# Causal masking of the attention scores moved from a mask matmul to threshold rows in the contraction plus a Pool select on the diagonal probability tiles

A Trainium2 kernel in raw Bass, reviewed for correctness before it was run.

## The reference

~~~python
import numpy as np
import jax
import jax.numpy as jnp
def _softmax(x, axis=-1):
    return jax.nn.softmax(x, axis=axis)
def _gelu(x):
    return jax.nn.gelu(x, approximate=True)
def _silu(x):
    return jax.nn.silu(x)
def _sigmoid(x):
    return jax.nn.sigmoid(x)
def _layernorm(x, axis=-1, eps=1e-05):
    m = jnp.mean(x, axis=axis, keepdims=True)
    v = jnp.var(x, axis=axis, keepdims=True)
    return (x - m) / jnp.sqrt(v + eps)
def _scatter_add(tgt, idx, src, axis=0):
    return tgt.at[idx].add(src)
def _segment_sum(src, seg, n):
    return jax.ops.segment_sum(src, seg, n)
kernel_name = 'mk_seq_postln_d1_jaxref_r8_3449e5'
def setup_inputs(seed: int=0):
    np.random.seed(seed)
    _w = jnp.asarray
    def _L0_attn_setup():
        import jax, jax.numpy as jnp
        import numpy as np
        import math
        N_EMBD = 256
        N_HEAD = 16
        RATIO_KV = 4
        N_HEAD_KV = N_HEAD // RATIO_KV
        HEAD_DIM = N_EMBD // N_HEAD
        def alibi_slopes(n_heads):
            def pow2_slopes(n):
                start = 2 ** (-2 ** (-(math.log2(n) - 3)))
                return [start * start ** i for i in range(n)]
            if math.log2(n_heads).is_integer():
                return jnp.array(pow2_slopes(n_heads), dtype=jnp.float32)
            cp2 = 2 ** math.floor(math.log2(n_heads))
            base = pow2_slopes(cp2)
            if n_heads <= 2 * cp2:
                s = base + base[0::2]
            else:
                s = base + base[0::2] + base[1::2]
            return jnp.array(s[:n_heads], dtype=jnp.float32)
        key = jax.random.key(seed)
        ks = jax.random.split(key, 5)
        B, T = (4, 256)
        scale = 1.0 / math.sqrt(N_EMBD)
        x = jax.random.normal(ks[0], (B, T, N_EMBD), dtype=jnp.float32)
        Wq = jax.random.normal(ks[1], (N_EMBD, N_EMBD), dtype=jnp.float32) * scale
        Wk = jax.random.normal(ks[2], (N_EMBD, N_HEAD_KV * HEAD_DIM), dtype=jnp.float32) * scale
        Wv = jax.random.normal(ks[3], (N_EMBD, N_HEAD_KV * HEAD_DIM), dtype=jnp.float32) * scale
        Wo = jax.random.normal(ks[4], (N_EMBD, N_EMBD), dtype=jnp.float32) * scale
        return {'x': x, 'Wq': Wq, 'Wk': Wk, 'Wv': Wv, 'Wo': Wo}
    _L0_attn_in = _L0_attn_setup()
    def _L0_ffn_setup():
        import jax, jax.numpy as jnp
        import numpy as np
        E, H, I = (8, 256, 512)
        TOP_K = 1
        B, S = (1, 256)
        key = jax.random.key(seed)
        ks = jax.random.split(key, 7)
        std = 0.02
        return {'hidden_states': jax.random.normal(ks[0], (B, S, H), dtype=jnp.float32), 'router_w': jax.random.normal(ks[1], (E, H), dtype=jnp.float32) * std, 'gate_up_proj': jax.random.normal(ks[2], (E, H, 2 * I), dtype=jnp.float32) * std, 'down_proj': jax.random.normal(ks[3], (E, I, H), dtype=jnp.float32) * std, 'shared_gate_w': jax.random.normal(ks[4], (H, I), dtype=jnp.float32) * std, 'shared_up_w': jax.random.normal(ks[5], (H, I), dtype=jnp.float32) * std, 'shared_down_w': jax.random.normal(ks[6], (I, H), dtype=jnp.float32) * std}
    _L0_ffn_in = _L0_ffn_setup()
    _d = {'L0_attn_x': _L0_attn_in['x'], 'L0_attn_Wq': _L0_attn_in['Wq'], 'L0_attn_Wk': _L0_attn_in['Wk'], 'L0_attn_Wv': _L0_attn_in['Wv'], 'L0_attn_Wo': _L0_attn_in['Wo'], 'L0_ffn_router_w': _L0_ffn_in['router_w'], 'L0_ffn_gate_up_proj': _L0_ffn_in['gate_up_proj'], 'L0_ffn_down_proj': _L0_ffn_in['down_proj'], 'L0_ffn_shared_gate_w': _L0_ffn_in['shared_gate_w'], 'L0_ffn_shared_up_w': _L0_ffn_in['shared_up_w'], 'L0_ffn_shared_down_w': _L0_ffn_in['shared_down_w']}
    _x0 = _d['L0_attn_x']
    _d['L0_attn_x'] = jax.random.normal(jax.random.fold_in(jax.random.key(seed), 1), (2, 1024, 256), dtype=_x0.dtype)
    del _x0
    return _d
def reference(L0_attn_x, L0_attn_Wq, L0_attn_Wk, L0_attn_Wv, L0_attn_Wo, L0_ffn_router_w, L0_ffn_gate_up_proj, L0_ffn_down_proj, L0_ffn_shared_gate_w, L0_ffn_shared_up_w, L0_ffn_shared_down_w):
    def _L0_attn_ref(x, Wq, Wk, Wv, Wo):
        import jax, jax.numpy as jnp
        import numpy as np
        import math
        N_EMBD = 256
        N_HEAD = 16
        RATIO_KV = 4
        N_HEAD_KV = N_HEAD // RATIO_KV
        HEAD_DIM = N_EMBD // N_HEAD
        def alibi_slopes(n_heads):
            def pow2_slopes(n):
                start = 2 ** (-2 ** (-(math.log2(n) - 3)))
                return [start * start ** i for i in range(n)]
            if math.log2(n_heads).is_integer():
                return jnp.array(pow2_slopes(n_heads), dtype=jnp.float32)
            cp2 = 2 ** math.floor(math.log2(n_heads))
            base = pow2_slopes(cp2)
            if n_heads <= 2 * cp2:
                s = base + base[0::2]
            else:
                s = base + base[0::2] + base[1::2]
            return jnp.array(s[:n_heads], dtype=jnp.float32)
        B, T, C = x.shape
        rep = N_HEAD // N_HEAD_KV
        q = (x @ Wq).reshape(B, T, N_HEAD, HEAD_DIM).transpose(0, 2, 1, 3)
        k = (x @ Wk).reshape(B, T, N_HEAD_KV, HEAD_DIM).transpose(0, 2, 1, 3)
        v = (x @ Wv).reshape(B, T, N_HEAD_KV, HEAD_DIM).transpose(0, 2, 1, 3)
        k = jnp.repeat(k, rep, axis=1)
        v = jnp.repeat(v, rep, axis=1)
        scale = 1.0 / math.sqrt(HEAD_DIM)
        att = jnp.einsum('bhqd,bhkd->bhqk', q, k) * scale
        slopes = alibi_slopes(N_HEAD)
        pos = jnp.arange(T)
        rel = pos[None, :] - pos[:, None]
        alibi = slopes[:, None, None] * rel[None, :, :].astype(jnp.float32)
        alibi = jnp.repeat(alibi, rep, axis=0)[:N_HEAD]
        att = att + alibi[None]
        causal = jnp.triu(jnp.full((T, T), -jnp.inf, dtype=jnp.float32), k=1)
        att = att + causal[None, None]
        att = jax.nn.softmax(att.astype(jnp.float32), axis=-1).astype(q.dtype)
        y = jnp.einsum('bhqk,bhkd->bhqd', att, v)
        y = y.transpose(0, 2, 1, 3).reshape(B, T, C)
        return y @ Wo
    def _L0_ffn_ref(hidden_states, router_w, gate_up_proj, down_proj, shared_gate_w, shared_up_w, shared_down_w):
        import jax, jax.numpy as jnp
        import numpy as np
        E, H, I = (8, 256, 512)
        TOP_K = 1
        B, S = (1, 256)
        orig_shape = hidden_states.shape
        x = hidden_states.reshape(-1, H)
        T = x.shape[0]
        logits = x @ router_w.T
        top_vals, top_idx = jax.lax.top_k(logits, TOP_K)
        scores = jnp.full_like(logits, -jnp.inf)
        scores = scores.at[jnp.arange(T)[:, None], top_idx].set(top_vals)
        scores = jax.nn.sigmoid(scores.astype(jnp.float32)).astype(logits.dtype)
        xr = x[None, :, :] * scores.T[:, :, None]
        gate_up = jnp.einsum('eth,ehf->etf', xr, gate_up_proj)
        gate, up = jnp.split(gate_up, 2, axis=-1)
        routed = jnp.einsum('etf,efh->eth', up * jax.nn.silu(gate), down_proj)
        routed_sum = routed.sum(axis=0)
        shared = jax.nn.silu(x @ shared_gate_w) * (x @ shared_up_w) @ shared_down_w
        return (shared + routed_sum).reshape(orig_shape)
    x = L0_attn_x
    x = _layernorm(x + _L0_attn_ref(x, L0_attn_Wq, L0_attn_Wk, L0_attn_Wv, L0_attn_Wo), axis=-1)
    x = _layernorm(x + _L0_ffn_ref(x, L0_ffn_router_w, L0_ffn_gate_up_proj, L0_ffn_down_proj, L0_ffn_shared_gate_w, L0_ffn_shared_up_w, L0_ffn_shared_down_w), axis=-1)
    return x
_drawn_inputs = setup_inputs
def setup_inputs(seed=0):
    import zlib
    import numpy as np
    out = dict(_drawn_inputs(seed))
    spreads = {}
    factors = {'L0_ffn_router_w': 6.582,
     'L0_ffn_gate_up_proj': 6.186,
     'L0_ffn_down_proj': 6.175,
     'L0_ffn_shared_gate_w': 8.0,
     'L0_ffn_shared_up_w': 8.0,
     'L0_ffn_shared_down_w': 8.0}
    for name, (base, spread) in spreads.items():
        noise = np.random.default_rng([zlib.crc32(name.encode()), seed]).standard_normal(out[name].shape)
        drawn = base * np.exp(spread * noise) if base else spread * noise
        out[name] = jnp.asarray(drawn.astype(out[name].dtype))
    for name, factor in factors.items():
        out[name] = (out[name] * factor).astype(out[name].dtype)
    return out
~~~

## The kernel before

This version passed the check below.

Parts that the change does not touch are left out, as marked.

~~~python
import concourse.bass as bass
from concourse import mybir
from contextlib import ExitStack
F32 = mybir.dt.float32
BF16 = mybir.dt.bfloat16
I32 = mybir.dt.int32
ALU = mybir.AluOpType
ACT = mybir.ActivationFunctionType
AX = mybir.AxisListType
P = 128
B, T, C = 2, 1024, 256
NTOK = B * T
NH, NG, D = 16, 4, 16
HG = NH // NG
NU = B * NG
E, H, I = 8, 256, 512
KC = C // P
NT = NTOK // P
CH = 512
NCH = NTOK // CH
TPC = CH // P
FC = I // P
NQ = T // P
M_ROWS, AL_ROWS = 3, 4
ROW0 = M_ROWS + AL_ROWS
Q_PART = (0, 0, 0, 1, 1, 2)
K_PART = (0, 1, 2, 0, 1, 0)
K_RUNS = ((0, 3), (3, 2), (5, 1))
KROWS = ROW0 + D * len(Q_PART)
SCALE = float(D) ** -0.5
EPS = 1e-5
MT = NTOK // P + E - 1
NZ = 4
VW = D + 1
VP = 32
STEP = 3
LOOPS = (NU - 2) // STEP
assert LOOPS * STEP == NU - 2
CF_ID, CF_SEL, CF_IOTA, CF_LE, CF_THR = 0, 128, 256, 264, 328
CF_J = CF_THR + NT
CF_TOK = CF_J + MT
CF_N = CF_TOK + NT
CB_ID, CB_MQK, CB_MKQ, CB_TRI, CB_ONE = 0, 128, 256, 768, 896
CB_N = 1024
def row_max_tiles():
    tiles = []
    for qi in range(NQ):
        w = min(qi + 1, 4) * P
        heads = [[0, 1, 2, 3]] if qi == 0 else [[0, 1], [2], [3]] if qi == 1 else [[h] for h in range(HG)]
        tiles += [(qi, hs[0], len(hs), 0, w, False) for hs in heads]
        if qi >= 4:
            w = (qi - 3) * P
            per = max(1, 4 * P // w) if w != 3 * P else 1
            tiles += [(qi, h, per, 4 * P, w, True) for h in range(0, HG, per)]
    return tiles
def prob_group(s):
    tiles = []
    for j in range(4):
        if s <= j:
            tiles.append((j, 0, j, s, s == 0, s == j))
        else:
            qi, i, at = NQ - 1 - j, s - j - 1, NQ - 2 - 2 * j
            kb = i if i < at else qi if i == at else i - 1
            tiles.append((j, 1, qi, kb, i == 0, s == GROUPS - 1))
    return tiles
def first_tiles(n):
    lots, i = len(JOBS) - FIRST_A, n - FIRST_A
    return range(i * (NA - 1) // lots, (i + 1) * (NA - 1) // lots)
JOBS = [(c, k) for c in (0, 1) for k in (0, 2)] + [(0, 1), (1, 1)] + [(c, k) for c in (2, 3) for k in (0, 2)] + [
    (2, 1), (3, 1)]
NJ = len(JOBS)
UNIT0_JOBS = 4
FIRST_A = 8
A_TILES = row_max_tiles()
NA = len(A_TILES) + 1
GROUPS = 9
SB = 3
LEAD, AHEAD = 2, 14
LONG, SHORT = "SMSMSMWMSM", "SMSMSMWMS"
ORDER = (SHORT, LONG) * 4 + (SHORT,)
assert NA % 2 == 0 and GROUPS % STEP == 0 and sum(o.count("M") for o in ORDER) == NA
def max_index(u, t, last=False):
    if t == NA - 1:
        return u * NA + NA - 1 if last else (u + 1) * NA + LEAD - 1
    if isinstance(u, int) and u == 0:
        return t
    return u * NA + (t - 1 if t < LEAD else t)
def max_stream(u):
    own = [(u, t) for t in range(NA - 1)]
    if u == 0:
        return own
    return own[:LEAD] + [(u - 1, NA - 1)] + own[LEAD:] + ([(u, NA - 1)] if u == NU - 1 else [])
def layer(nc, x_d, xT_d, wq_d, wk_d, wv_d, wo_d, rt_d, gu_d, dn_d, sg_d, su_d, sd_d, cf_d, cb_d, al_d, one_d, zero_d,
          out_d):
    with ExitStack() as ctx:
        def sb(name, shape, dt=F32):
            return ctx.enter_context(nc.sbuf_tensor(name, shape, dt))
        def sem(name):
            return ctx.enter_context(nc.semaphore(name))
        qparts_d = nc.dram_tensor("qparts", [3, NU * HG * D, T], BF16, kind="Internal").ap()
        kparts_d = nc.dram_tensor("kparts", [3, NU * D, T], BF16, kind="Internal").ap()
        yT_d = nc.dram_tensor("yT", [2, 4, VP, B * NH, P], F32, kind="Internal").ap()
        rden_d = nc.dram_tensor("rden", [B, 2, 4, NH, P], F32, kind="Internal").ap()
        xs_d = nc.dram_tensor("xs", [MT * P, C + 1], F32, kind="Internal").ap()
        acc_d = nc.dram_tensor("acc", [NTOK + NZ, C], F32, kind="Internal").ap()
        ps = ctx.enter_context(nc.psum_tensor("ps", [P, 8, 512], F32))
        wgu = sb("wgu", [P, E * KC * 2 * I])
        qk_or_dn = sb("qk_or_dn", [P, E * FC * H])
        qk16 = qk_or_dn[:, :].bitcast(BF16)
        Q6 = [qk16[:, i * HG * T:(i + 1) * HG * T].rearrange("p (h t) -> p h t", h=HG) for i in range(STEP)]
        k_at = STEP * HG * T
        K6 = [qk16[:, k_at + i * T:k_at + (i + 1) * T] for i in range(STEP)]
        wdn = qk_or_dn
        wsg = sb("wsg", [P, KC, I])
        wsu = sb("wsu", [P, KC, I])
        wsd = sb("wsd", [P, FC, H])
        x_all = sb("x_all", [P, NT, C])
        probs = sb("probs", [P, 3 * 4, 512])
        pr2 = probs[:, :, :].rearrange("p a b -> p (a b)")
        xTc = pr2[:, 0:NCH * KC * CH].rearrange("p (c k t) -> p c k t", c=NCH, k=KC)
        x1T = pr2[:, 0:KC * NTOK].rearrange("p (k t) -> p k t", k=KC)
        rows = sb("rows", [P, NT, C + 1])
        V_all = sb("V_all", [P, NU, NQ, VW])
        Vs = sb("Vs", [P, STEP, NQ, VP])
        yU = sb("yU", [P, 2, 512])
        wq = yU[:, 0, :].rearrange("p (k n) -> p k n", k=KC)
        wkv = yU[:, 1, 0:KC * P].rearrange("p (k n) -> p k n", k=KC)
        wo = sb("wo", [P, KC, C])
        rt = sb("rt", [P, KC, E])
        cf = sb("cf", [P, CF_N])
        cb = sb("cb", [P, CB_N], BF16)
        tmp = sb("tmp", [P, 4096 + 2 * (C + 1)])
        t16 = tmp[:, 0:3 * 3 * CH // 2].bitcast(BF16)
# ... lines 134 to 147 left out
        z = [rows[:, i, 0:C] for i in range(NZ)]
        mx0 = sb("mx0", [P, HG, NQ])
        mx1 = sb("mx1", [P, HG, 4])
        mrest = sb("mrest", [P, HG * NQ])
        mparts = sb("mparts", [P, 3, HG * NQ], BF16)
        mrow = sb("mrow", [3 * HG * NQ, P], BF16)
        credit = sb("credit", [1, 8])
        bst = sb("bst", [P, NT, 6])
# ... lines 156 to 171 left out
        slotf = sb("slotf", [P, NT])
        slot = sb("slot", [P, NT], I32)
        after = sb("after", [P, MT, E])
        etf = sb("etf", [P, MT])
        et = sb("et", [P, MT], I32)
        tok = sb("tok", [P, MT], I32)
        zst = [sb(f"zst{i}", [P, 6]) for i in range(NZ)]
        zmv = [sb(f"zmv{i}", [P, 2]) for i in range(NZ)]
        zrs = [sb(f"zrs{i}", [P, 1]) for i in range(NZ)]
        idf = cf[:, CF_ID:CF_ID + P]
        sel = cf[0:NH, CF_SEL:CF_SEL + P]
        def hidden_part(c, f):
            return hT0 if f == 0 and c % 2 else hT[:, f, :]
        id16 = cb[:, CB_ID:CB_ID + P]
        mask_qk = cb[:, CB_MQK:CB_MQK + P]
        mask_kq = cb[:, CB_MKQ:CB_MKQ + HG * P]
        tri = cb[:, CB_TRI:CB_TRI + P]
        ones = cb[:, CB_ONE:CB_ONE + P]
        s_wq, s_w0, s_x, s_wo, s_wsh, s_wgu, s_wdn = (
            sem(n) for n in ("s_wq", "s_w0", "s_x", "s_wo", "s_wsh", "s_wgu", "s_wdn"))
        s_xT = [sem(f"s_xT{i}") for i in range(NCH)]
        s_prj, s_ph, s_pr, s_pm, s_pl, s_vT, s_vps, s_vev = (
            sem(n) for n in ("s_prj", "s_ph", "s_pr", "s_pm", "s_pl", "s_vT", "s_vps", "s_vev"))
        s_pw = [sem(f"s_pw{i}") for i in range(3)]
        s_one, s_seen = sem("s_one"), sem("s_seen")
        s_qk = [sem(f"s_qk{i}") for i in range(STEP)]
        s_vinit, s_vs = sem("s_vinit"), sem("s_vs")
        s_aps, s_amax, s_split, s_mparts, s_mrow = (
            sem(n) for n in ("s_aps", "s_amax", "s_split", "s_mparts", "s_mrow"))
        s_st, s_exp, s_pv, s_yev = (sem(n) for n in ("s_st", "s_exp", "s_pv", "s_yev"))
        s_yst = [sem(f"s_yst{i}") for i in range(2)]
        s_den, s_rd, s_rds = sem("s_den"), sem("s_rd"), sem("s_rds")
        s_ch = [sem(f"s_ch{i}") for i in range(NCH)]
        s_rb, s_yn, s_op, s_res, s_bn, s_rstd, s_x1, s_tp, s_x1T, s_lg = (
            sem(n) for n in ("s_rb", "s_yn", "s_op", "s_res", "s_bn", "s_rstd", "s_x1", "s_tp", "s_x1T", "s_lg"))
        s_half = sem("s_half")
        s_zero, s_zf = sem("s_zero"), sem("s_zf")
        s_rt, s_oh, s_rank, s_ez, s_score, s_slot, s_xsc = (
            sem(n) for n in ("s_rt", "s_oh", "s_rank", "s_ez", "s_score", "s_slot", "s_xsc"))
        s_sc = sem("s_sc")
        s_g, s_u, s_sg, s_h, s_dn, s_acc = (sem(n) for n in ("s_g", "s_u", "s_sg", "s_h", "s_dn", "s_acc"))
        s_xs = [sem(f"s_xs{i}") for i in range(2)]
        s_et, s_ete, s_eg, s_eu, s_es, s_eh, s_eht, s_ehe, s_ed = (
            sem(n) for n in ("s_et", "s_ete", "s_eg", "s_eu", "s_es", "s_eh", "s_eht", "s_ehe", "s_ed"))
        s_accd, s_tok = (sem(n) for n in ("s_accd", "s_tok"))
        s_zin = [sem(f"s_zin{i}") for i in range(NZ)]
        s_z, s_zst, s_zmv, s_zrs, s_fin = (sem(n) for n in ("s_z", "s_zst", "s_zmv", "s_zrs", "s_fin"))
        s_out = [sem(f"s_out{i}") for i in range(NZ)]
        S_QK = 16 * (2 + len(Q_PART) + len(K_RUNS))
        def a_bank(u, t):
            if u == 0 and t < NA - 1:
                return t % 3
            return (0, 1, 7)[max_index(u, t, u == NU - 1) % 3]
        block = ctx.enter_context(nc.Block())
        @block.sync
        def _(sp):
            def wait_for(sem, value):
                sp.wait_ge(sem, value)
                sp.sem_inc(s_seen, 1)
            def load_unit(u, i):
# ... lines 232 to 234 left out
            def load_unit_head(u, i):
                sp.dma_start(Q6[i][0:M_ROWS, :, :].rearrange("p h t -> p (h t)"), zero_d).then_inc(s_qk[i], 16)
                sp.dma_start(K6[i][M_ROWS:ROW0, :], al_d[bass.ds(u * AL_ROWS, AL_ROWS), :]).then_inc(s_qk[i], 16)
            def load_unit_q(u, i):
                for s, part in enumerate(Q_PART):
                    r = ROW0 + s * D
                    sp.dma_start(Q6[i][r:r + D, :, :], qparts_d[part, bass.ds(u * HG * D, HG * D), :]
                                 .rearrange("(h d) t -> d h t", h=HG)).then_inc(s_qk[i], 16)
            def load_unit_k(u, i):
                for s, n in K_RUNS:
                    r = ROW0 + s * D
                    sp.dma_start(K6[i][r:r + n * D, :], kparts_d[0:n, bass.ds(u * D, D), :]).then_inc(s_qk[i], 16)
            def store_y(u, bank):
                wait_for(s_yev, u * 2 + (bank + 1 + 2))
                sp.dma_start(yT_d[bank].rearrange("j d h t -> (j d) h t")[:, bass.ds(u * HG, HG), :],
                             yU[:, bank, :].rearrange("p (h t) -> p h t", h=HG)).then_inc(s_yst[bank], 16)
            def max_rows(u, i, last=False):
                sp.wait_ge(s_amax, max_index(u, NA - 1, last) + 1)
                n = HG * NQ
                for p in range(3):
                    sp.dma_start(Q6[i][p:p + 1, :, :].rearrange("o h t -> o (h t)")
                                 .rearrange("o (a b) -> o a b", a=n),
                                 mrow[p * n:(p + 1) * n, :]).then_inc(s_mrow, 16)
# ... lines 258 to 273 left out
            def load_rden(c):
                sp.dma_start(rdc[c % 2].rearrange("h (j t) -> h j t", j=TPC),
                             rden_d[c // 2, c % 2].rearrange("j h t -> h j t")).then_inc(s_ch[c], 16)
            def step(u, k, last=False, more=True):
                if more:
                    sp.wait_ge(s_pv, u * GROUPS + 3)
                    load_unit(u + 2, (k + 2) % STEP)
                store_y(u, 0)
                if not last:
                    max_rows(u + 1, (k + 1) % STEP, isinstance(u, int) and u == NU - 2)
                store_y(u, 1)
            def load_x(c):
                sp.dma_start(xTc[:, c], xT_d[:, c * CH:(c + 1) * CH].rearrange("(k p) t -> p k t", p=P)
                             ).then_inc(s_xT[c], 16)
            load_x(0)
            sp.dma_start(wq, wq_d.rearrange("(k p) n -> p k n", p=P)).then_inc(s_wq, 16)
            sp.dma_start(wkv[:, :, 0:NG * D], wk_d.rearrange("(k p) n -> p k n", p=P)).then_inc(s_w0, 16)
            sp.dma_start(wkv[:, :, NG * D:P], wv_d.rearrange("(k p) n -> p k n", p=P)).then_inc(s_w0, 16)
            load_x(1)
            sp.dma_start(cf[:], cf_d).then_inc(s_w0, 16)
            sp.dma_start(cb[:], cb_d).then_inc(s_w0, 16)
            load_x(2)
            load_x(3)
            for i in range(STEP):
                sp.dma_start(Q6[i][M_ROWS:ROW0, :, :].rearrange("p h t -> p (h t)"), one_d).then_inc(s_one, 16)
                sp.dma_start(K6[i][0:M_ROWS, :], one_d[0:M_ROWS, 0:T]).then_inc(s_one, 16)
            for n in range(NJ):
                sp.wait_ge(s_pl, n + 1)
                c, k = JOBS[n]
                b, col = c // 2, (c % 2) * CH
                if k < 2:
                    r, m, dst = b * NH * D + k * P, P, qparts_d
                else:
                    r, m, dst = b * NG * D, NG * D, kparts_d
                sp.dma_start(dst[:, r:r + m, col:col + CH].rearrange("a r t -> r a t"),
                             parts0[n % 3][0:m, :, :]).then_inc(s_pw[n % 3], 16)
                if n == UNIT0_JOBS:
                    for i in range(3):
                        sp.wait_ge(s_pw[i], 16 * ((UNIT0_JOBS + 2 - i) // 3))
                    load_unit_head(0, 0)
                    load_unit_k(0, 0)
                if n == UNIT0_JOBS + 1:
# ... lines 316 to 323 left out
            max_rows(0, 0)
            with sp.Fori(0, LOOPS, 1) as it:
                for k in range(STEP):
                    step(it * STEP + k, k)
            for u in range(LOOPS * STEP, NU):
                step(u, u % STEP, last=(u == NU - 1), more=False)
                if u == NU - 2:
                    load_den(0)
                    store_rden(0)
# ... lines 333 to 335 left out
            for i in range(2):
                sp.wait_ge(s_yst[i], 16 * (NU + 1))
            load_den(1)
            load_yT(2)
# ... lines 340 to 346 left out
            for e in range(E):
                sp.dma_start(wdn[:, e * FC * H:(e + 1) * FC * H].rearrange("p (f n) -> p f n", f=FC),
                             dn_d[e].rearrange("(f p) n -> p f n", p=P)).then_inc(s_wdn, 16)
            def load_tile(j, k):
                sp.dma_start(xs[k], xs_d[bass.ds(j * P, P), :]).then_inc(s_xs[k], 16)
# ... lines 352 to 368 left out
        def _(pe):
            pe.wait_ge(s_wq, 16)
            def job(n):
# ... lines 372 to 380 left out
                mm.then_inc(s_prj, 1)
            def values(c):
                pe.wait_ge(s_vT, c + 1)
                if c >= 1:
                    pe.wait_ge(s_vev, c)
                for t in range(TPC):
                    mm = pe.transpose(ps[:, 3, t * NG * D:(t + 1) * NG * D], vT[:, t * P:(t + 1) * P],
                                      cf[NG * D:P, CF_ID + NG * D:CF_ID + P])
                mm.then_inc(s_vps, 1)
            def max_tile(u, k, t):
                bank = a_bank(u, t)
                i = max_index(u, t, u == NU - 1)
                if i >= 3:
                    pe.wait_ge(s_amax, i - 2)
                if t == NA - 1:
                    pe.wait_ge(s_mparts, u + 1)
                    pe.transpose(ps[0:3 * HG * NQ, bank, 0:P // 2].bitcast(BF16),
                                 mparts[:, :, :].rearrange("p a b -> p (a b)"), id16).then_inc(s_aps, 1)
                    return
                qi, h0, nh, k0, w, _ = A_TILES[t]
                diag = qi * P - k0
                for i in range(nh):
                    q = Q6[k][0:KROWS, h0 + i, qi * P:(qi + 1) * P]
                    o = ps[:, bank, i * w:(i + 1) * w]
                    masked = diag < w
                    mm = pe.matmul(o, q, K6[k][0:KROWS, k0:k0 + w], start=True, stop=not masked)
                    if masked:
                        mm = pe.matmul(o[:, diag:diag + P], id16, mask_qk, start=False, stop=True)
                mm.then_inc(s_aps, 1)
            def score(u, s, p):
                k, i = u % STEP, u * (4 * GROUPS) + 4 * s + p
                _, _, qi, kb, _, _ = prob_group(s)[p]
                if s == 0 and p == 0:
                    pe.wait_ge(s_mrow, u * 48 + 48)
                    pe.wait_ge(s_vs, u + 1)
                pe.wait_ge(s_exp, i + 1)
                o = ps[:, 4 + i % SB, :]
                if kb == qi:
                    pe.matmul(o, id16, mask_kq, start=True, stop=False)
                pe.matmul(o, K6[k][0:KROWS, kb * P:(kb + 1) * P], Q6[k][0:KROWS, :, qi * P:(qi + 1) * P],
                          start=kb != qi, stop=True).then_inc(s_st, 1)
            def weigh(u, s):
                pe.wait_ge(s_exp, u * (4 * GROUPS) + 4 * s + 4 + SB)
                if s <= 1:
                    pe.wait_ge(s_yev, u * 2 + s + 1)
                for j, bank, _, kb, begins, ends in prob_group(s):
                    mm = pe.matmul(ps[32 * j:32 * j + VP, 2 + bank, :], Vs[:, u % STEP, kb, :],
                                   probs[:, 4 * (s % 3) + j, :], start=begins, stop=ends, skip_group_check=True)
                mm.then_inc(s_pv, 1)
            def some(todo, n):
                for v, t in todo[:n]:
                    if t == 0:
                        pe.wait_ge(s_qk[v % STEP], S_QK * (v // STEP + 1))
                    max_tile(v, v % STEP, t)
                del todo[:n]
            def step(u):
                todo = max_stream(u + 1)[AHEAD:] if u + 1 < NU else []
                if u + 2 < NU:
                    todo += max_stream(u + 2)[:AHEAD]
                for s in range(1, GROUPS + 1):
                    at = 0
                    for c in ORDER[s - 1]:
                        if c == "M":
                            some(todo, 1)
                        elif c == "W":
                            weigh(u, s - 1)
                        elif s < GROUPS or u + 1 < NU:
                            score(u + s // GROUPS, s % GROUPS, at)
                            at += 1
                assert not todo
            for n in range(NJ):
                if n == 1:
                    pe.wait_ge(s_w0, 16 * 4)
                job(n)
                if n and JOBS[n - 1][1] == 2:
                    values(JOBS[n - 1][0])
                if n == FIRST_A + 1:
                    pe.wait_ge(s_one, 32 * STEP)
                    pe.wait_ge(s_qk[0], S_QK)
                if n > FIRST_A:
                    for t in first_tiles(n - 1):
                        max_tile(0, 0, t)
            for t in first_tiles(NJ - 1):
                max_tile(0, 0, t)
            some(max_stream(1)[:AHEAD], AHEAD)
            for p in range(4):
                score(0, 0, p)
            for u in range(NU):
                step(u)
            def spread(c):
                pe.wait_ge(s_ch[c], 16 * (KC * TPC + 1))
                if c >= 2:
                    pe.wait_ge(s_yn, c - 1)
                pe.matmul(ps[:, c % 2, :], sel, rdc[c % 2], start=True, stop=True).then_inc(s_rb, 1)
            def project(c):
                pe.wait_ge(s_yn, c + 1)
                for t in range(TPC):
                    n = c * TPC + t
                    at = TPC - 1 - t if c % 2 else t
                    if n >= 2:
                        pe.wait_ge(s_res, n - 1)
                    for kc in range(KC):
                        mm = pe.matmul(ps[:, 2 + n % 2, 0:C], yTc[c % 3][:, kc, at * P:(at + 1) * P], wo[:, kc, :],
                                       start=kc == 0, stop=kc == KC - 1)
                    mm.then_inc(s_op, 1)
# ... lines 486 to 501 left out
            def gate_up(n):
                c, f = n // FC, n % FC
                if n >= 2:
                    pe.wait_ge(s_h, n - 1)
                for w, bank, done in ((wsg, 0, s_g), (wsu, 1, s_u)):
                    for kc in range(KC):
                        mm = pe.matmul(ps[:, bank + 2 * (n % 2), :], w[:, kc, f * P:(f + 1) * P],
                                       x1T[:, kc, c * CH:(c + 1) * CH], start=kc == 0, stop=kc == KC - 1)
                    mm.then_inc(done, 1)
# ... lines 511 to 528 left out
            pe.wait_ge(s_wo, 32)
            pe.wait_ge(s_yev, 2 * NU + 2)
            spread(0)
            for c in range(NCH):
# ... lines 533 to 610 left out
        def _(act):
# ... lines 612 to 638 left out
            def load_gate_up(e):
                act.dma_start(wgu[:, e * KC * 2 * I:(e + 1) * KC * 2 * I].rearrange("p (k n) -> p k n", k=KC),
                              gu_d[e].rearrange("(k p) n -> p k n", p=P)).then_inc(s_wgu, 16)
            def zero_slots():
                act.wait_ge(s_zero, 1 + NZ)
# ... lines 644 to 647 left out
            def weights(u, s):
                for p in range(4):
                    act.wait_ge(s_st, u * (4 * GROUPS) + 4 * s + p + 1)
                    if p == 0:
                        act.wait_ge(s_pv, u * GROUPS + s + 1)
                    act.activation(probs[:, 4 * (s % 3) + p, :], ps[:, 4 + (4 * s + p) % SB, :], ACT.Exp, scale=SCALE
                                   ).then_inc(s_exp, 1)
            def step(u, last=False):
                for s in range(1, GROUPS):
                    if isinstance(u, int) and u == NU - 2 and s <= 5:
# ... lines 658 to 663 left out
                    if s == 4:
                        act.wait_ge(s_pv, u * GROUPS + 4 + 3)
                        act.wait_ge(s_yst[0], u * 16 + 16)
                        act.activation(yU[:, 0, :], ps[:, 2, :], ACT.Copy).then_inc(s_yev, 1)
                if not last:
                    weights(u + 1, 0)
                act.wait_ge(s_pv, u * GROUPS + GROUPS + 3)
                act.wait_ge(s_yst[1], u * 16 + 16)
                act.activation(yU[:, 1, :], ps[:, 3, :], ACT.Copy).then_inc(s_yev, 1)
            weights(0, 0)
            with act.Fori(0, LOOPS, 1) as it:
# ... lines 675 to 718 left out
        def _(dve):
# ... lines 720 to 737 left out
            dve.wait_ge(s_vev, NCH)
            dve.memset(credit[:, 0:1], 0.0).then_inc(s_exp, SB)
            dve.memset(credit[:, 1:2], 0.0).then_inc(s_pv, 3)
            dve.memset(credit[:, 2:3], 0.0).then_inc(s_yev, 2)
            dve.memset(credit[:, 3:4], 0.0).then_inc(s_yst[0], 16)
            dve.memset(credit[:, 4:5], 0.0).then_inc(s_yst[1], 16)
            def split_max(u):
                dve.wait_ge(s_amax, max_index(u, NA - 2) + 1)
                dve.tensor_tensor(mx0[:, :, 4:NQ], mx0[:, :, 4:NQ], mx1[:], ALU.max).then_inc(s_split, 1)
                dve.wait_ge(s_split, u * 4 + 1)
                m = mx0[:, :, :].rearrange("p h q -> p (h q)")
                dve.tensor_scalar(mparts[:, 0, :], m, -1.0, None, ALU.mult).then_inc(s_split, 1)
                dve.wait_ge(s_split, u * 4 + 2)
                dve.scalar_tensor_tensor(mrest[:], m, -1.0, mparts[:, 0, :], ALU.mult, ALU.subtract
# ... lines 752 to 756 left out
            def turned_max(u):
                dve.wait_ge(s_aps, max_index(u, NA - 1, u == NU - 1) + 1)
                if u > 0:
                    dve.wait_ge(s_mrow, u * 48)
# ... lines 761 to 824 left out
            def hidden(n):
# ... lines 826 to 828 left out
                if f == 0 and c >= 2:
                    dve.wait_ge(s_dn, TPC * (c - 1))
                elif f >= 1 and c >= 1:
                    dve.wait_ge(s_dn, TPC * c)
                dve.tensor_tensor(hidden_part(c, f), sG[n % 2], ps[:, 2 * (n % 2) + 1, :], ALU.mult).then_inc(s_h, 1)
# ... lines 834 to 837 left out
            chain(dve.tensor_tensor(many[:], cnt[:, :].rearrange("p (e o) -> p e o", o=1).broadcast_to([P, E, NT]),
                                    cf[:, CF_THR:CF_THR + NT].rearrange("p (o n) -> p o n", o=1)
                                    .broadcast_to([P, E, NT]), ALU.is_gt))
            chain(dve.tensor_reduce(cnt[:], many[:], AX.X, ALU.add))
            chain(dve.tensor_tensor(cum[:], cnt[:, :].rearrange("p (o e) -> p o e", o=1).broadcast_to([P, E, E]),
                                    cf[:, CF_LE:CF_LE + E * E].rearrange("p (a b) -> p a b", a=E), ALU.mult))
            chain(dve.tensor_reduce(end[:], cum[:], AX.X, ALU.add))
            chain(dve.tensor_tensor(start[:], end[:], cnt[:], ALU.subtract))
            chain(dve.tensor_scalar(start[:], start[:], float(P), None, ALU.mult))
            chain(dve.tensor_tensor(place[:], ps[:, 7, 0:NT * E].rearrange("p (n e) -> p n e", e=E),
                                    start[:, :].rearrange("p (o e) -> p o e", o=1).broadcast_to([P, NT, E]), ALU.add))
            chain(dve.tensor_tensor(place[:], place[:], oh[:], ALU.mult))
            chain(dve.tensor_reduce(slotf[:], place[:], AX.X, ALU.add))
            chain(dve.tensor_copy(slot[:], slotf[:]))
            chain(dve.tensor_tensor(after[:], cf[:, CF_J:CF_J + MT].rearrange("p (j o) -> p j o", o=1)
                                    .broadcast_to([P, MT, E]),
                                    end[:, :].rearrange("p (o e) -> p o e", o=1).broadcast_to([P, MT, E]), ALU.is_ge))
            chain(dve.tensor_reduce(etf[:], after[:], AX.X, ALU.add))
            chain(dve.tensor_scalar(etf[:], etf[:], float(E - 1), None, ALU.min))
            dve.tensor_copy(et[:], etf[:]).then_inc(s_slot, 1)
            for n in range(2, FC):
# ... lines 859 to 899 left out
        def _(pool):
# ... lines 901 to 903 left out
            for i in range(NZ):
                pool.memset(rows[:, i::NZ, C:C + 1], float(NTOK + i)).then_inc(s_zero, 1)
            pool.memset(half[:], -0.5).then_inc(s_half, 1)
            for n in range(NJ):
                m = P if JOBS[n][1] < 2 else NG * D
                pool.wait_ge(s_pm, n + 1)
                pool.tensor_tensor(parts0[n % 3][0:m, 2, :], rest0[n % 3][0:m, :], parts0[n % 3][0:m, 1, :],
                                   ALU.subtract).then_inc(s_pl, 1)
            pool.wait_ge(s_vinit, 2)
            pool.wait_ge(s_vev, NCH)
            def values(u, k):
                pool.tensor_copy(Vs[:, k, :, 0:VW], V_all[:, bass.ds(u, 1), :, :].rearrange("p o n d -> p (o n) d")
                                 ).then_inc(s_vs, 1)
            for u in range(2):
                values(u, u)
            with pool.Fori(0, LOOPS, 1) as it:
                for k in range(STEP):
                    pool.wait_ge(s_pv, it * (STEP * GROUPS) + (k * GROUPS + 3))
                    values(it * STEP + (k + 2), (k + 2) % STEP)
            def inverse_root(c, done, value, out_sem, n_out):
                v = slice(c * TPC, (c + 1) * TPC)
                pool.wait_ge(done, value)
                pool.tensor_scalar(rstd[:, v], mv[:, v, 1], EPS, None, ALU.add).then_inc(s_half, 1)
                pool.wait_ge(s_half, n_out)
                pool.tensor_tensor(rstd[:, v], rstd[:, v], half[:, v], ALU.pow).then_inc(out_sem, 1)
            for c in range(NCH):
                inverse_root(c, s_bn, 2 * TPC * (c + 1), s_rstd, c + 2)
            pool.wait_ge(s_slot, 1)
            pool.wait_ge(s_score, 1)
            pool.wait_ge(s_zf, 48)
            pool.tensor_copy(rows[:, :, C], cf[:, CF_TOK:CF_TOK + NT]).then_inc(s_xsc, 1)
            for n in range(NT):
                pool.tensor_scalar(rows[:, n, 0:C], x_all[:, n, :], score[:, n:n + 1], None, ALU.mult
                                   ).then_inc(s_xsc, 1)
            for n in range(NT):
                pool.wait_ge(s_xsc, n + 2)
                pool.indirect_dma_start(xs_d, bass.IndirectOffsetOnAxis(ap=slot[:, n:n + 1], axis=0), rows[:, n, :],
                                        None).then_inc(s_sc, 16)
            pool.wait_ge(s_sc, 16 * NT)
            pool.wait_ge(s_accd, 16 * NCH)
            def fetch(j):
                pool.wait_ge(s_tok, j + 1)
                if j >= NZ:
                    pool.wait_ge(s_out[j % NZ], (j // NZ) * 16)
                pool.indirect_dma_start(z[j % NZ], None, acc_d, bass.IndirectOffsetOnAxis(ap=tok[:, j:j + 1], axis=0)
                                        ).then_inc(s_zin[j % NZ], 16)
            def spread_of(j):
                k = j % NZ
                pool.wait_ge(s_zmv, j + 1)
                pool.tensor_scalar(zrs[k][:], zmv[k][:, 1:2], EPS, None, ALU.add).then_inc(s_zrs, 1)
                pool.wait_ge(s_zrs, 2 * j + 1)
                pool.tensor_tensor(zrs[k][:], zrs[k][:], half[:, 0:1], ALU.pow).then_inc(s_zrs, 1)
            def store(j):
                pool.wait_ge(s_fin, j + 1)
                pool.indirect_dma_start(out_d, bass.IndirectOffsetOnAxis(ap=tok[:, j:j + 1], axis=0), z[j % NZ], None
                                        ).then_inc(s_out[j % NZ], 16)
            for j in range(2):
# ... lines 961 to 968 left out
def constants():
    bf16 = mybir.dt.np(BF16)
    import numpy as np
    cf = np.zeros((P, CF_N), np.float32)
    cf[:, CF_ID:CF_ID + P] = np.eye(P)
    cf[0:NH, CF_SEL:CF_SEL + P] = np.arange(P)[None, :] % NH == np.arange(NH)[:, None]
    cf[:, CF_IOTA:CF_IOTA + E] = np.arange(E) - E
    cf[:, CF_THR:CF_THR + NT] = np.arange(NT) * P
    cf[:, CF_LE:CF_LE + E * E] = (np.arange(E)[None, :] <= np.arange(E)[:, None]).ravel()
    cf[:, CF_J:CF_J + MT] = np.arange(MT)
    cf[:, CF_TOK:CF_TOK + NT] = np.arange(NT)[None, :] * P + np.arange(P)[:, None]
    big = -3e38
    a = np.arange(P)
    cb = np.zeros((P, CB_N), np.float32)
    cb[:, CB_ID:CB_ID + P] = np.eye(P)
    cb[:, CB_MQK:CB_MQK + P] = np.where(a[None, :] > a[:, None], big, 0)
    cb[:, CB_MKQ:CB_MKQ + HG * P] = np.tile(np.where(a[:, None] > a[None, :], big, 0), (1, HG))
    cb[:, CB_TRI:CB_TRI + P] = a[:, None] < a[None, :]
    cb[:, CB_ONE:CB_ONE + P] = 1
    cb = cb.astype(bf16)
    base = 2.0 ** (-2.0 ** -1)
    slopes = np.array([base * base ** i for i in range(NG)], np.float32).astype(np.float64)
    rest = np.arange(T)[None, :] * slopes[:, None] / SCALE
    al = np.zeros((NG, AL_ROWS, T), bf16)
    for p in range(AL_ROWS):
        al[:, p] = rest.astype(bf16)
        rest = rest - al[:, p].astype(np.float64)
    al = np.concatenate([al.reshape(NG * AL_ROWS, T)] * B)
    one = np.ones((AL_ROWS, HG * T), bf16)
    zero = np.zeros((M_ROWS, HG * T), bf16)
    return {"cf": cf, "cb": cb, "al": al, "one": one, "zero": zero}
def kernel(L0_attn_x, L0_attn_Wq, L0_attn_Wk, L0_attn_Wv, L0_attn_Wo, L0_ffn_router_w, L0_ffn_gate_up_proj,
           L0_ffn_down_proj, L0_ffn_shared_gate_w, L0_ffn_shared_up_w, L0_ffn_shared_down_w):
    import numpy as np
    import concourse.bacc as bacc
    from concourse.bass_utils import run_bass_kernel_spmd
    x = np.ascontiguousarray(L0_attn_x).reshape(NTOK, C)
    arrays = {
        "x": x, "xT": np.ascontiguousarray(x.T), "wq": L0_attn_Wq, "wk": L0_attn_Wk, "wv": L0_attn_Wv,
        "wo": np.asarray(L0_attn_Wo).reshape(NH, D, C).transpose(1, 0, 2).reshape(NH * D, C),
        "rt": np.ascontiguousarray(np.asarray(L0_ffn_router_w).T),
        "gu": L0_ffn_gate_up_proj,
        "dn": L0_ffn_down_proj, "sg": L0_ffn_shared_gate_w, "su": L0_ffn_shared_up_w, "sd": L0_ffn_shared_down_w,
    }
    arrays = {n: np.ascontiguousarray(a) for n, a in arrays.items()} | constants()
    nc = bacc.Bacc("TRN2", target_bir_lowering=False, num_devices=1)
    aps = [nc.dram_tensor(f"in_{n}", a.shape, mybir.dt.from_np(a.dtype), kind="ExternalInput").ap()
           for n, a in arrays.items()]
    out = nc.dram_tensor("out", (NTOK + NZ, C), F32, kind="ExternalOutput").ap()
    layer(nc, *aps, out)
    r = run_bass_kernel_spmd(nc, [{f"in_{n}": a for n, a in arrays.items()}], core_ids=[0])
    return r.results[0]["out"][:NTOK].reshape(B, T, C)
~~~

## The change

The change removes the extra identity-times-mask matmul from each diagonal score tile. Twenty-four constant rows are appended to the Q and K operands, so that the score matmul itself pushes keys in a later 32-wide sub-block to about -1e38. GpSimd then zeroes what remains of the upper triangle in the exponentiated diagonal tile with `affine_select`. Tiles within a group are sorted so that the diagonal one comes first, which gives GpSimd the most time before the weighting matmul needs it.

~~~diff
--- before.py
+++ after.py
@@ -25,9 +25,13 @@
 ROW0 = M_ROWS + AL_ROWS
 Q_PART = (0, 0, 0, 1, 1, 2)
 K_PART = (0, 1, 2, 0, 1, 0)
 K_RUNS = ((0, 3), (3, 2), (5, 1))
-KROWS = ROW0 + D * len(Q_PART)
+TH0 = ROW0 + D * len(Q_PART)
+SUBS = 32
+TH = NQ * (P // SUBS - 1)
+KROWS = TH0 + TH
+assert KROWS <= P
 SCALE = float(D) ** -0.5
 EPS = 1e-5
 MT = NTOK // P + E - 1
 NZ = 4
@@ -39,10 +43,10 @@
 CF_ID, CF_SEL, CF_IOTA, CF_LE, CF_THR = 0, 128, 256, 264, 328
 CF_J = CF_THR + NT
 CF_TOK = CF_J + MT
 CF_N = CF_TOK + NT
-CB_ID, CB_MQK, CB_MKQ, CB_TRI, CB_ONE = 0, 128, 256, 768, 896
-CB_N = 1024
+CB_ID, CB_MQK, CB_TRI, CB_ONE = 0, 128, 256, 384
+CB_N = 512
 def row_max_tiles():
     tiles = []
     for qi in range(NQ):
         w = min(qi + 1, 4) * P
@@ -61,9 +65,9 @@
         else:
             qi, i, at = NQ - 1 - j, s - j - 1, NQ - 2 - 2 * j
             kb = i if i < at else qi if i == at else i - 1
             tiles.append((j, 1, qi, kb, i == 0, s == GROUPS - 1))
-    return tiles
+    return sorted(tiles, key=lambda tile: tile[2] != tile[3])
 def first_tiles(n):
     lots, i = len(JOBS) - FIRST_A, n - FIRST_A
     return range(i * (NA - 1) // lots, (i + 1) * (NA - 1) // lots)
 JOBS = [(c, k) for c in (0, 1) for k in (0, 2)] + [(0, 1), (1, 1)] + [(c, k) for c in (2, 3) for k in (0, 2)] + [
@@ -89,9 +93,9 @@
     own = [(u, t) for t in range(NA - 1)]
     if u == 0:
         return own
     return own[:LEAD] + [(u - 1, NA - 1)] + own[LEAD:] + ([(u, NA - 1)] if u == NU - 1 else [])
-def layer(nc, x_d, xT_d, wq_d, wk_d, wv_d, wo_d, rt_d, gu_d, dn_d, sg_d, su_d, sd_d, cf_d, cb_d, al_d, one_d, zero_d,
+def layer(nc, x_d, xT_d, wq_d, wk_d, wv_d, wo_d, rt_d, gu_d, dn_d, sg_d, su_d, sd_d, cf_d, cb_d, al_d, one_d, zero_d, thq_d, thk_d,
           out_d):
     with ExitStack() as ctx:
         def sb(name, shape, dt=F32):
             return ctx.enter_context(nc.sbuf_tensor(name, shape, dt))
@@ -183,9 +187,8 @@
         def hidden_part(c, f):
             return hT0 if f == 0 and c % 2 else hT[:, f, :]
         id16 = cb[:, CB_ID:CB_ID + P]
         mask_qk = cb[:, CB_MQK:CB_MQK + P]
-        mask_kq = cb[:, CB_MKQ:CB_MKQ + HG * P]
         tri = cb[:, CB_TRI:CB_TRI + P]
         ones = cb[:, CB_ONE:CB_ONE + P]
         s_wq, s_w0, s_x, s_wo, s_wsh, s_wgu, s_wdn = (
             sem(n) for n in ("s_wq", "s_w0", "s_x", "s_wo", "s_wsh", "s_wgu", "s_wdn"))
@@ -197,9 +200,9 @@
         s_qk = [sem(f"s_qk{i}") for i in range(STEP)]
         s_vinit, s_vs = sem("s_vinit"), sem("s_vs")
         s_aps, s_amax, s_split, s_mparts, s_mrow = (
             sem(n) for n in ("s_aps", "s_amax", "s_split", "s_mparts", "s_mrow"))
-        s_st, s_exp, s_pv, s_yev = (sem(n) for n in ("s_st", "s_exp", "s_pv", "s_yev"))
+        s_st, s_exp, s_mask, s_pv, s_yev = (sem(n) for n in ("s_st", "s_exp", "s_mask", "s_pv", "s_yev"))
         s_yst = [sem(f"s_yst{i}") for i in range(2)]
         s_den, s_rd, s_rds = sem("s_den"), sem("s_rd"), sem("s_rds")
         s_ch = [sem(f"s_ch{i}") for i in range(NCH)]
         s_rb, s_yn, s_op, s_res, s_bn, s_rstd, s_x1, s_tp, s_x1T, s_lg = (
@@ -296,8 +299,10 @@
             load_x(3)
             for i in range(STEP):
                 sp.dma_start(Q6[i][M_ROWS:ROW0, :, :].rearrange("p h t -> p (h t)"), one_d).then_inc(s_one, 16)
                 sp.dma_start(K6[i][0:M_ROWS, :], one_d[0:M_ROWS, 0:T]).then_inc(s_one, 16)
+                sp.dma_start(Q6[i][TH0:KROWS, :, :].rearrange("p h t -> p (h t)"), thq_d).then_inc(s_one, 16)
+                sp.dma_start(K6[i][TH0:KROWS, :], thk_d).then_inc(s_one, 16)
             for n in range(NJ):
                 sp.wait_ge(s_pl, n + 1)
                 c, k = JOBS[n]
                 b, col = c // 2, (c % 2) * CH
@@ -414,19 +419,19 @@
                     pe.wait_ge(s_mrow, u * 48 + 48)
                     pe.wait_ge(s_vs, u + 1)
                 pe.wait_ge(s_exp, i + 1)
                 o = ps[:, 4 + i % SB, :]
-                if kb == qi:
-                    pe.matmul(o, id16, mask_kq, start=True, stop=False)
                 pe.matmul(o, K6[k][0:KROWS, kb * P:(kb + 1) * P], Q6[k][0:KROWS, :, qi * P:(qi + 1) * P],
-                          start=kb != qi, stop=True).then_inc(s_st, 1)
+                          start=True, stop=True).then_inc(s_st, 1)
             def weigh(u, s):
                 pe.wait_ge(s_exp, u * (4 * GROUPS) + 4 * s + 4 + SB)
                 if s <= 1:
                     pe.wait_ge(s_yev, u * 2 + s + 1)
-                for j, bank, _, kb, begins, ends in prob_group(s):
+                if s < GROUPS - 1:
+                    pe.wait_ge(s_mask, u * (GROUPS - 1) + s + 1)
+                for p, (j, bank, _, kb, begins, ends) in enumerate(prob_group(s)):
                     mm = pe.matmul(ps[32 * j:32 * j + VP, 2 + bank, :], Vs[:, u % STEP, kb, :],
-                                   probs[:, 4 * (s % 3) + j, :], start=begins, stop=ends, skip_group_check=True)
+                                   probs[:, 4 * (s % 3) + p, :], start=begins, stop=ends, skip_group_check=True)
                 mm.then_inc(s_pv, 1)
             def some(todo, n):
                 for v, t in todo[:n]:
                     if t == 0:
@@ -454,9 +459,9 @@
                 job(n)
                 if n and JOBS[n - 1][1] == 2:
                     values(JOBS[n - 1][0])
                 if n == FIRST_A + 1:
-                    pe.wait_ge(s_one, 32 * STEP)
+                    pe.wait_ge(s_one, 64 * STEP)
                     pe.wait_ge(s_qk[0], S_QK)
                 if n > FIRST_A:
                     for t in first_tiles(n - 1):
                         max_tile(0, 0, t)
@@ -915,12 +920,20 @@
                 pool.tensor_copy(Vs[:, k, :, 0:VW], V_all[:, bass.ds(u, 1), :, :].rearrange("p o n d -> p (o n) d")
                                  ).then_inc(s_vs, 1)
             for u in range(2):
                 values(u, u)
-            with pool.Fori(0, LOOPS, 1) as it:
-                for k in range(STEP):
-                    pool.wait_ge(s_pv, it * (STEP * GROUPS) + (k * GROUPS + 3))
-                    values(it * STEP + (k + 2), (k + 2) % STEP)
+            zero = pool.to_reg(0.0)
+            def mask_probs(u, s):
+                pool.wait_ge(s_exp, u * (4 * GROUPS) + 4 * s + 1 + SB)
+                tile = probs[:, 4 * (s % 3), :].rearrange("p (h t) -> p h t", h=HG)
+                pool.affine_select(tile, tile, [[0, HG], [1, P]], ALU.is_ge, zero, base=0, channel_multiplier=-1
+                                   ).then_inc(s_mask, 1)
+            for u in range(NU):
+                for s in range(GROUPS - 1):
+                    mask_probs(u, s)
+                    if s == 1 and u + 2 < NU:
+                        pool.wait_ge(s_pv, u * GROUPS + 3)
+                        values(u + 2, (u + 2) % STEP)
             def inverse_root(c, done, value, out_sem, n_out):
                 v = slice(c * TPC, (c + 1) * TPC)
                 pool.wait_ge(done, value)
                 pool.tensor_scalar(rstd[:, v], mv[:, v, 1], EPS, None, ALU.add).then_inc(s_half, 1)
@@ -981,9 +994,8 @@
     a = np.arange(P)
     cb = np.zeros((P, CB_N), np.float32)
     cb[:, CB_ID:CB_ID + P] = np.eye(P)
     cb[:, CB_MQK:CB_MQK + P] = np.where(a[None, :] > a[:, None], big, 0)
-    cb[:, CB_MKQ:CB_MKQ + HG * P] = np.tile(np.where(a[:, None] > a[None, :], big, 0), (1, HG))
     cb[:, CB_TRI:CB_TRI + P] = a[:, None] < a[None, :]
     cb[:, CB_ONE:CB_ONE + P] = 1
     cb = cb.astype(bf16)
     base = 2.0 ** (-2.0 ** -1)
@@ -995,9 +1007,12 @@
         rest = rest - al[:, p].astype(np.float64)
     al = np.concatenate([al.reshape(NG * AL_ROWS, T)] * B)
     one = np.ones((AL_ROWS, HG * T), bf16)
     zero = np.zeros((M_ROWS, HG * T), bf16)
-    return {"cf": cf, "cb": cb, "al": al, "one": one, "zero": zero}
+    at = np.array([t for t in range(T) if t % P and t % SUBS == 0])
+    thk = (np.arange(T)[None, :] >= at[:, None]).astype(bf16)
+    thq = np.tile(np.where(np.arange(T)[None, :] < at[:, None], -1e38, 0), (1, HG)).astype(bf16)
+    return {"cf": cf, "cb": cb, "al": al, "one": one, "zero": zero, "thq": thq, "thk": thk}
 def kernel(L0_attn_x, L0_attn_Wq, L0_attn_Wk, L0_attn_Wv, L0_attn_Wo, L0_ffn_router_w, L0_ffn_gate_up_proj,
            L0_ffn_down_proj, L0_ffn_shared_gate_w, L0_ffn_shared_up_w, L0_ffn_shared_down_w):
     import numpy as np
     import concourse.bacc as bacc
~~~

## The check

The check is the build for the chip, then a run in the instruction-level simulator with its race detector on. The run must end, and the outputs must be finite and agree with the reference within bounds. The ways it can end:

A. it passes
B. a data race: two accesses to the same memory (SBUF, PSUM or DRAM) that nothing orders, a PSUM bank conflict among them
C. a semaphore race: a wait that different increments can meet, or an increment or clear that is not ordered with a wait and can change what the wait sees
D. deadlock or hang: instructions wait on each other for ever, whether the build finds the cycle, the simulator stops, or the run times out
E. NaN or inf turns up in an output or on the way
F. wrong values: finite, but they differ from the reference by more than the check allows
G. a read of memory that was never written or still holds another tile's data, or an access out of bounds
H. the build refuses the kernel: no space, an operand or instruction that the hardware rules do not allow, or a check of the builder such as low-precision accumulation
I. the chip stops the program with an error

## The review, before the run

**Shapes and constants.** `TH0 = 7 + 96 = 103`, `TH = 8*3 = 24` and `KROWS = 127`, which fits. `thq` is [24, 4096] and `thk` is [24, 1024]; both match their DMA targets and the argument order of `layer`. Per-unit loads write only rows 0–102, so the threshold rows persist. `s_one` receives 4 DMAs × 16 × 3 = 192, and PE waits for `64 * STEP` = 192 before any max tile. The `cb` offsets repack to 512 columns without overlap.

**Threshold algebra.** A (key, query) pair gains -1e38 for each threshold with query < at <= key. Off-diagonal tiles with kb < qi gain exactly 0. Diagonal tiles gain up to three, or -3e38, which is finite; the exponential then gives 0.

**Unmasked triangle inside 32.** ALiBi adds at most 31 × 0.707 ≈ 22 above the row maximum, plus a score difference of perhaps 10. The exponential stays near 1e14, finite, before Pool clears it. The select keeps query - key >= 0, which is the right triangle.

**Tile order.** The diagonal cases are s = j for s = 0..3 and s = 7 - j for s = 4..7. Each of groups 0..7 has exactly one and group 8 has none. After the sort it is p = 0. `score`, `weights` and `weigh` all index by p. Begin and end flags travel with the tuple, and the four j lie in different quadrants.

**Orders on `probs`.**
- Pool waits for `s_exp` at 36u + 4s + 1 + SB, so exp p = 0 has landed.
- `weigh` waits for `s_mask` at 8u + s + 1, and Pool increments in that order, 64 in all.
- ACT reuses a slot only after `s_pv` shows that the weighting three groups back is done, and that weighting waited for the mask.
- The later `x1T` alias is ordered through PE in the same way.
- The DVE credit precedes the first ACT increment through PE's own wait, so the counts are unambiguous.

**`Vs` and deadlock.** `values(u + 2)` still waits for `s_pv >= 9u + 3`, meaning unit u - 1 is finished. At that point Pool has masked (u,0) and (u,1). PE issues `weigh(u-1, 8)`, which needs no mask, before any score of (u,1). No cycle is found.

**Build.** `affine_select` works in place on fp32 SBUF, partition by partition, with a register fill. A small risk remains in the operand form.

**Least trusted place: the row-max pass.** `max_tile` also contracts over `Q6[k][0:KROWS, ...]` and `K6[k][0:KROWS, ...]`, so the threshold rows enter there as well. It still adds the old mask with `pe.matmul(o[:, diag:diag + P], id16, mask_qk, start=False, stop=True)`, whose entries are `big = -3e38`.

Take a diagonal block with query 0 and key 32. The first matmul leaves about -1e38, and the second accumulates -3e38. The sum is -4e38, beyond the fp32 limit of 3.4028e38. Query 0 and key 96 gives -6e38.

The Trainium skill's TensorE page says accumulation is fp32 into PSUM, so these cells become -inf. They fill six of the sixteen 32×32 sub-blocks of every diagonal max tile, for every head and unit. The first arises in `max_tile(0, 0, 0)`, before any score is computed. The old code had only -3e38 plus a small score there, which is finite.

DVE then reduces over cells holding -inf. Each row includes its own diagonal element, so the maximum stays finite and correct, and neither NaN nor inf should reach the output. The result therefore turns on whether non-finite values in intermediate data stop the run. If the simulator demands finite values as it executes, this fails at once. If only outputs are examined, it passes. The score path was kept within range (three times -1e38), but the max path sums both masks.

Chances: A 0.31, B 0.02, C 0.01, D 0.02, E 0.57, F 0.03, G 0.01, H 0.02, I 0.01.

Forecast: E

## The result

The version produced NaN or inf.

~~~text
NonfiniteError: ps has 24576 nonfinite elements, 37.5%
~~~

## The repair

A later version passed the same check. Against the failing version:

~~~diff
--- before.py
+++ after.py
@@ -1004,19 +1004,19 @@
     al = np.zeros((NG, AL_ROWS, T), bf16)
     for p in range(AL_ROWS):
         al[:, p] = rest.astype(bf16)
         rest = rest - al[:, p].astype(np.float64)
     al = np.concatenate([al.reshape(NG * AL_ROWS, T)] * B)
     one = np.ones((AL_ROWS, HG * T), bf16)
     zero = np.zeros((M_ROWS, HG * T), bf16)
     at = np.array([t for t in range(T) if t % P and t % SUBS == 0])
     thk = (np.arange(T)[None, :] >= at[:, None]).astype(bf16)
-    thq = np.tile(np.where(np.arange(T)[None, :] < at[:, None], -1e38, 0), (1, HG)).astype(bf16)
+    thq = np.tile(np.where(np.arange(T)[None, :] < at[:, None], -1e37, 0), (1, HG)).astype(bf16)
     return {"cf": cf, "cb": cb, "al": al, "one": one, "zero": zero, "thq": thq, "thk": thk}
 def kernel(L0_attn_x, L0_attn_Wq, L0_attn_Wk, L0_attn_Wv, L0_attn_Wo, L0_ffn_router_w, L0_ffn_gate_up_proj,
            L0_ffn_down_proj, L0_ffn_shared_gate_w, L0_ffn_shared_up_w, L0_ffn_shared_down_w):
     import numpy as np
     import concourse.bacc as bacc
     from concourse.bass_utils import run_bass_kernel_spmd
     x = np.ascontiguousarray(L0_attn_x).reshape(NTOK, C)
     arrays = {
         "x": x, "xT": np.ascontiguousarray(x.T), "wq": L0_attn_Wq, "wk": L0_attn_Wk, "wv": L0_attn_Wv,
~~~

## Why

**The fault.** The change appends 24 threshold rows to both operands and widens `KROWS` to 127. Two PE paths contract over `KROWS`. `score` lost its identity-times-mask matmul in the same change. `max_tile` did not: its first matmul now reads the threshold rows, and it still ends with

`mm = pe.matmul(o[:, diag:diag + P], id16, mask_qk, start=False, stop=True)`

So a diagonal block in the row-max pass is masked twice. The first mask comes from `thq`, built with `np.where(np.arange(T)[None, :] < at[:, None], -1e38, 0)`. The second comes from `mask_qk`, built with `big = -3e38`.

**The arithmetic.** Cut a diagonal block into 32 × 32 sub-blocks, query sub-block a and key sub-block b. For b > a, exactly b - a thresholds satisfy query < at <= key, so the first matmul leaves about -1e38, -2e38 or -3e38. The accumulating matmul adds -3e38, which gives about -4e38, -5e38 or -6e38. The fp32 limit is about 3.403e38, so all three overflow. For b = a no threshold fires and the sum stays at about -3e38 or at the score. For b < a the cell is unmasked.

**The message.** There are six pairs with b > a among sixteen, which is 37.5%. 24576 / 0.375 = 65536 = 128 × 512, one full bank across all partitions. `A_TILES[0]` is `qi` 0 with four heads and `w` 128, so it consists of four diagonal blocks side by side, and 4 × 6 × 1024 = 24576. The one part-two tile of `qi` 4 has the same make-up, but it comes later in `A_TILES`, and PE issues tile 0 of unit 0 first. The message therefore fits `max_tile(0, 0, 0)` exactly.

**Which instruction raised it.** The message does not name one. Each matmul on this tile writes only 128 × 128 cells, so a count over 65536 cells suggests an instruction that spans the whole bank, such as the DVE reduction. Those DVE lines are left out, so this remains an inference.

**The repair.** One constant changes: `-1e38` becomes `-1e37` in `thq`. The worst cell is now three times -1e37 plus -3e38, about -3.3e38. The rounding of the two constants to bf16 is a fraction of a percent, so the sum stays inside the fp32 range. The score path loses nothing, because one threshold times `SCALE` is still -2.5e36 and its exponential is 0. The overflow itself is removed, so this is a cure and not a way round the check. The margin is about 3%, so a larger `big` or a fourth threshold per block would need the sum again.

**What has nothing to do with it.** The Pool `affine_select`, `s_mask`, the sorted `prob_group`, the repacked `cb` and the `64 * STEP` wait are all unchanged in the version that passed.

**What is not settled.** The run stopped at the non-finite cells, so the output of the failing version was not seen. By the code, each query row holds its own unmasked diagonal key, so a maximum over the row would ignore -inf and remain finite.

## On a chip

Probably only the checker objects: the overflowed cells feed a row maximum that also includes a finite diagonal score, and the score path tops out at about -3e38. This rests on reading the code; no run on a chip is shown, and how PSUM accumulation and the DVE maximum treat an overflow or -inf is stated nowhere above.

## The review in hindsight

The review was right, and one step decided it: it asked which other code contracts over `KROWS`, found `max_tile`, and added the two masks there: "The sum is -4e38, beyond the fp32 limit of 3.4028e38." Its count, "six of the sixteen 32×32 sub-blocks", is the 37.5% of the message, and it placed the first occurrence in `max_tile(0, 0, 0)`, which fits the 24576 cells.

Two small points. The six-of-sixteen share holds per diagonal block, not for "every diagonal max tile": a one-head tile 512 columns wide with one diagonal block has a smaller share. The 0.31 left on a pass reflected doubt about whether a non-finite intermediate stops the run, not doubt about the kernel. The message settles that it does.

## What to carry to other kernels

When rows are added to a shared contraction operand, list every matmul that reads that operand, not only the one the rows were meant for. Where two additive masks can meet in one accumulator, add their worst cases, with multiplicity, against the fp32 limit of about 3.4e38: here 3e38 plus a single 1e38 was already too much. A masked cell that overflows to infinity can stop the check even when a later maximum would discard it.
